# A change to a kernel

A Trainium2 kernel in raw Bass. Each change is traced through the code before it is run; then its result is given, and at the end why.

## The inputs

From the reference program:

~~~python
kernel_name = 'mk_seq_preln_d1_jaxref_r8_62a4be'
~~~

The reference program's inputs, by name, type and shape:

~~~text
L0_attn_hidden_states: float32 [8, 512, 128]
L0_attn_Wq: float32 [128, 1024]
L0_attn_Wk: float32 [128, 1024]
L0_attn_Wv: float32 [128, 1024]
L0_attn_Wo: float32 [1024, 128]
L0_attn_rel_bias: float32 [32, 16]
L0_ffn_keys: float32 [16, 128]
L0_ffn_w1: float32 [16, 512, 128]
L0_ffn_b1: float32 [16, 512]
L0_ffn_w2: float32 [16, 128, 512]
L0_ffn_b2: float32 [16, 128]
L0_ffn_rw: float32 [16, 128]
L0_ffn_rb: float32 [16]
~~~

## The kernel

This version passes the check below. Parts that the changes do not touch are left out, as marked.

~~~python
from contextlib import ExitStack
import concourse.bass as bass
from concourse import mybir
F32 = mybir.dt.float32
F32R = mybir.dt.float32r
BF16 = mybir.dt.bfloat16
U32 = mybir.dt.uint32
I32 = mybir.dt.int32
ALU = mybir.AluOpType
ACT = mybir.ActivationFunctionType
AX = mybir.AxisListType
P = 128
DH = 64
TC = 4
TOP = 4
EPS = 1e-5
BIG = 3.0e38
def layer_kernel(nc, x, wq, wk, wv, wo, rel_bias, onehot, ident, expert_no, before_tok, region, home_row, pad,
                 block_no, upto, seg_row, par_step, experts, b2, keys_t, rw_t, rb, out):
    T, D = x.shape
    S = TC * P
    NB = T // S
    LAST = NB - 1
    NCH = T // P
    H = wq.shape[1] // DH
    NPR = H // 2
# ... lines 27 to 29 left out
    NBUCKET = rel_bias.shape[0]
    ROLL = 2 * S
    STRIP = S + (TC - 1) * P
    NEAR = 3 * P
    FAR = (STRIP - NEAR) // 2
    VW = 2 * P
    TILES = 2 * TC
    CHUNKS = NPR * TILES
    VISITS = NPR * TC
# ... lines 39 to 42 left out
    UN = 8
# ... lines 44 to 49 left out
    assert EARLY <= ((T - S) * TOP - NE * (BLK - 1)) // BLK
    PEEL = 2 * UN
    LAG = 2
# ... lines 53 to 55 left out
    CH_D = TC // 2
# ... lines 57 to 60 left out
    with ExitStack() as ctx:
        def sb(name, shape, dt=F32, stack=ctx):
            return stack.enter_context(nc.sbuf_tensor(name, shape, dt))
        def sem(name):
            return ctx.enter_context(nc.semaphore(name))
        x_all = sb("x_all", [P, NCH, D])
        idn = sb("idn", [P, P])
# ... lines 68 to 71 left out
        rstd = sb("rstd", [P, 2, TC])
# ... lines 73 to 114 left out
        AHEAD = max(0, NE * EW - (H - 1) * STRIP)
        shared = sb("shared", [P, AHEAD + H * STRIP + PROBS])
        strips = shared[:, AHEAD:AHEAD + H * STRIP].rearrange("p (h m) -> p h m", h=H)
        prob = shared[:, AHEAD + H * STRIP:].rearrange("p (c h s) -> p c h s", c=TC, h=2)
# ... lines 119 to 121 left out
        xnt_hi = sb("xnt_hi", [P, S], F32R, attn)
# ... lines 123 to 130 left out
        nmax = sb("nmax", [P, TILES], stack=attn)
        rsum = sb("rsum", [P, TILES], stack=attn)
        rinv = sb("rinv", [P, TILES], stack=attn)
        turned = sb("turned", [P, 2, TC, TC, 2, BK], stack=attn)
        pt_d = sb("pt_d", [P, 2, TC, TC, 2, BK], stack=attn)
        pt_e = sb("pt_e", [P, 2, TC, 2 * P], stack=attn)
# ... lines 137 to 139 left out
        stage.append(pt_e[:].rearrange("p h j q -> p (h j q)")[:, 0:H * DH])
# ... lines 141 to 145 left out
        roll_dram = nc.dram_tensor("roll_dram", [H, ROLL], F32, kind="Internal").ap()
        pt_dram = nc.dram_tensor("pt_dram", [2, 2, P, TC, TC * 2 * BK], F32, kind="Internal").ap()
        xs_dram = nc.dram_tensor("xs_dram", [NE * REGION + BLK, D + 1], F32, kind="Internal").ap()
        y_dram = nc.dram_tensor("y_dram", [TOP * T, D], F32, kind="Internal").ap()
        y_rows = y_dram.rearrange("(n p k c) d -> n p k c d", p=P, k=TOP, c=TC)
        banks = [ctx.enter_context(nc.psum_tensor(f"bank{n}", [P, 512], F32)) for n in range(8)]
        ps_s, ps_t, ps_a, ps_o = banks[0:4], banks[4:6], banks[6], banks[7]
        ld_x0, ld_x1, ld_x, ld_c, ld_w = sem("ld_x0"), sem("ld_x1"), sem("ld_x"), sem("ld_c"), [sem(f"ld_w{n}") for n in "kqv"]
        ld_wo, roll_st, ld_strip = sem("ld_wo"), sem("roll_st"), [sem(f"ld_strip{g}") for g in range(H // TC)]
        ld_r, one_rdy, bf_rdy = sem("ld_r"), sem("one_rdy"), sem("bf_rdy")
        w_hi_rdy, w_lo_rdy = sem("w_hi_rdy"), sem("w_lo_rdy")
        roll_mm, roll_cp = sem("roll_mm"), sem("roll_cp")
        far_mm, far_cp, far_rdy, far_late = sem("far_mm"), sem("far_cp"), sem("far_rdy"), sem("far_late")
        half_rdy = sem("half_rdy")
        st_rdy, mv_rdy, ve_rdy, rstd_rdy, xn_rdy = (sem(n) for n in ("st_rdy", "mv_rdy", "ve_rdy", "rstd_rdy", "xn_rdy"))
        xt_rdy, xhi_rdy, xlo_rdy = sem("xt_rdy"), sem("xhi_rdy"), sem("xlo_rdy")
        k_rdy, q_rdy, v_rdy = sem("k_rdy"), sem("q_rdy"), sem("v_rdy")
# ... lines 163 to 169 stand in the diff
        st2, mv2, ve2, rstd2, xn2 = (sem(n) for n in ("st2", "mv2", "ve2", "rstd2", "xn2"))
        xt2_rdy, xcp_rdy, l_rdy, lg_rdy, top_rdy, idx_rdy = (sem(n) for n in (
            "xt2_rdy", "xcp_rdy", "l_rdy", "lg_rdy", "top_rdy", "idx_rdy"))
        diff_rdy, idxf_rdy, ev_rdy, es_rdy, ei_rdy, wt_rdy = (sem(n) for n in (
            "diff_rdy", "idxf_rdy", "ev_rdy", "es_rdy", "ei_rdy", "wt_rdy"))
        pick_rdy, mask_rdy, rank_rdy, free_rdy, carry_rdy, sel_rdy, slotf_rdy, slot_rdy = (sem(n) for n in (
            "pick_rdy", "mask_rdy", "rank_rdy", "free_rdy", "carry_rdy", "sel_rdy", "slotf_rdy", "slot_rdy"))
        copy_rdy, sent = sem("copy_rdy"), [sem("sent_even"), sem("sent_odd")]
        ld_ex, tab, at_rdy = sem("ld_ex"), sem("tab"), sem("at_rdy")
        def far_strips(a, first, end):
            return strips[:, first:end, a * (FAR + NEAR):a * (FAR + NEAR) + FAR]
        def far_bias(a, first, end):
            return far_sb[:, a, first:end].unsqueeze(2).broadcast_to([P, end - first, FAR])
        def pair_after(b, i, k):
            return divmod(b * NPR + i + k, NPR)
        def before(b, i, k):
            return divmod(b * NPR + i - k, NPR)
        def score_bank(v, hh):
            return ps_s[(2 * v + hh) % 4]
        def route_bank(n):
            return ps_a if n == LAST else ps_t[1]
        def run_steps(step, drain):
            for b in range(NB):
# ... lines 193 to 195 left out
        def exists(b):
            return b >= 0
        def goes_on(b):
            return b <= LAST
# ... lines 200 to 206 left out
        def route_pe(pe, n, stage_no):
            to = route_bank(n)
            if stage_no == 0:
                pe.wait_ge(xn2, (n + 1) * TC)
                for c in range(TC):
                    mm = pe.transpose(to[:, c * P:(c + 1) * P], copies[:, c, 0, 0:D], idn[:])
                mm.then_inc(xt2_rdy, 1)
            elif stage_no == 1:
                pe.wait_ge(xcp_rdy, n + 1)
                for c in range(TC):
                    mm = pe.matmul(to[:, c * NE:(c + 1) * NE], xt[:, c * P:(c + 1) * P], rk[:], start=True, stop=True)
                mm.then_inc(l_rdy, 1)
            else:
# ... lines 220 to 222 left out
                for c in range(TC):
                    mm = pe.matmul(to[:, (c + 1) * NE:(TC + 1) * NE], ones_bf[:],
                                   mask[:, c:c + 1, :].broadcast_to([P, TC - c, NE]),
                                   start=False, stop=True, skip_group_check=True)
                mm.then_inc(rank_rdy, 1)
        SCATTERS = TC * TOP
        SENT = SCATTERS // 2 * 16
        def route_pool(pool, n, stage_no):
            if stage_no == "rstd":
                if n:
                    for parity in range(2):
                        pool.wait_ge(sent[parity], n * SENT)
                    pool.nop(nofuse=True)
                pool.wait_ge(ve2, n + 1)
                pool.tensor_tensor(rstd[:, 1], var_eps[:, 1], minus_half[:], ALU.pow).then_inc(rstd2, 1)
            elif stage_no == "copy":
                pool.wait_ge(xn2, (n + 1) * TC)
                pool.nop(nofuse=True)
                pool.tensor_copy(copies[:, :, 1, 0:D], copies[:, :, 0, 0:D]).then_inc(copy_rdy, 1)
                pool.tensor_copy(copies[:, :, :, D], home_sb[:, bass.ds(n * TC, TC), 0:2]).then_inc(copy_rdy, 1)
            else:
                k, c = stage_no // TC, stage_no % TC
                if stage_no == 0:
                    pool.wait_ge(copy_rdy, n * 4 + 2)
                    pool.wait_ge(slot_rdy, n + 1)
                    pool.nop(nofuse=True)
                if k >= 2 and c == 0:
                    pool.wait_ge(sent[k % 2], n * SENT + SENT // 2)
                    pool.nop(nofuse=True)
                    pool.tensor_copy(copies[:, :, k % 2, D:D + 1], home_sb[:, bass.ds(n * TC, TC), k:k + 1])\
                        .then_inc(copy_rdy, 1)
                    pool.wait_ge(copy_rdy, n * 4 + k + 1)
                    pool.nop(nofuse=True)
                pool.indirect_dma_start(xs_dram, bass.IndirectOffsetOnAxis(
                    ap=slot[:, c * TOP + k:c * TOP + k + 1], axis=0), copies[:, c, k % 2, :], None).then_inc(sent[k % 2], 16)
        def moments_of(dve, n, q, stage_no, st, mv, ve):
# ... lines 259 to 261 left out
            elif stage_no == 1:
# ... lines 263 to 269 left out
        def normalise(dve, n, q, to, ready, done):
            dve.wait_ge(ready, n + 1)
            for c in range(TC):
                dve.tensor_scalar(to[:, c, :], x_all[:, bass.ds(n * TC + c, 1), :], moments[:, q, c, 0:1],
                                  rstd[:, q, c:c + 1], ALU.subtract, ALU.mult).then_inc(done, 1)
        def route_dve(dve, n, stage_no):
# ... lines 276 to 280 left out
            elif stage_no == 3:
                normalise(dve, n, 1, copies[:, :, 0, 0:D], rstd2, xn2)
            elif stage_no == 4:
# ... lines 284 to 286 left out
            elif stage_no == 5:
# ... lines 288 to 291 left out
            elif stage_no == 6:
# ... lines 293 to 298 left out
            elif stage_no == 7:
                dve.wait_ge(idx_rdy, (n + 1) * TC)
                dve.tensor_copy(idxf[:], idx[:, :, 0:TOP]).then_inc(idxf_rdy, 1)
            elif stage_no == 8:
# ... lines 303 to 305 left out
            elif stage_no == 9:
# ... lines 307 to 309 left out
            elif stage_no == 10:
                dve.wait_ge(ev_rdy, n + 1)
                dve.tensor_reduce(esum[:], ev[:], AX.X, ALU.add).then_inc(es_rdy, 1)
            elif stage_no == 11:
                dve.wait_ge(es_rdy, n + 1)
                dve.reciprocal(einv[:], esum[:]).then_inc(ei_rdy, 1)
            elif stage_no == 12:
# ... lines 317 to 319 left out
            elif stage_no == 13:
# ... lines 321 to 323 left out
            elif stage_no == 14:
# ... lines 325 to 329 left out
            elif stage_no == 15:
# ... lines 331 to 337 left out
        def early_table(dve, stage_no):
# ... lines 339 to 347 left out
            elif stage_no == 1:
# ... lines 349 to 353 left out
                dve.tensor_reduce(ends16[:], cum, AX.X, ALU.add).then_inc(tab, 1)
            elif stage_no == 2:
                dve.wait_ge(tab, 6)
                dve.tensor_tensor(past, blkno_sb[:, 0:EARLY].unsqueeze(2).broadcast_to([1, EARLY, NE]),
                                  ends16[:].unsqueeze(1).broadcast_to([1, EARLY, NE]), ALU.is_ge).then_inc(tab, 1)
            elif stage_no == 3:
                dve.wait_ge(tab, 7)
                dve.tensor_reduce(eob[:], past, AX.X, ALU.add).then_inc(tab, 1)
            elif stage_no == 4:
                dve.wait_ge(tab, 8)
                dve.tensor_scalar(par_at[:, 0:EARLY], eob[:], float(NE - 1), float(EW), ALU.min, ALU.mult).then_inc(at_rdy, 1)
                dve.tensor_tensor(past, past, jump16[:].unsqueeze(1).broadcast_to([1, EARLY, NE]), ALU.mult).then_inc(tab, 1)
            else:
                dve.wait_ge(tab, 9)
                dve.tensor_reduce(hops16[:], past, AX.X, ALU.add).then_inc(tab, 1)
                dve.wait_ge(tab, 10)
# ... lines 370 to 389 stand in the diff
        def _(sp):
            sp.dma_start(rb_sb[:], rel_bias).then_inc(ld_c, 16)
            sp.dma_start(onehot_sb, onehot.rearrange("n (a m) -> n a m", a=2)).then_inc(ld_c, 16)
            sp.dma_start(x_all[:, 0:TC, :], x[0:S].rearrange("(n p) d -> p n d", p=P)).then_inc(ld_x0, 16)
            sp.dma_start(idn[:], ident).then_inc(ld_c, 16)
            for n, w in enumerate((wk, wq, wv)):
                sp.dma_start(stage[n], w).then_inc(ld_w[n], 16)
            sp.wait_ge(roll_cp, 2)
            sp.dma_start(roll_dram.rearrange("h (a m) -> h a m", a=2), roll_sb).then_inc(roll_st, 16)
            sp.wait_ge(roll_st, 16)
            def load_strips(g):
                sp.dma_start(strips[:, g * TC:(g + 1) * TC, FAR:FAR + NEAR],
                             bass.AP(roll_dram.tensor, g * TC * ROLL + FAR, [[1, P], [ROLL, TC], [1, NEAR]]))\
                    .then_inc(ld_strip[g], 16)
            def load_expert(e):
                sp.dma_start(params[:, e * EW:e * EW + B2], experts[e]).then_inc(ld_ex, 16)
# ... lines 406 to 434 left out
            def step(b, i):
                turn_weights(b, i)
                n = b * NPR + i + 1
                if 2 <= n < NB:
                    sp.dma_start(x_all[:, n * TC:(n + 1) * TC, :],
                                 x[n * S:(n + 1) * S].rearrange("(n p) d -> p n d", p=P)).then_inc(ld_x, 16)
                if b == LAST:
                    sp.wait_ge(neg_rdy, LAST * CHUNKS + (i + 1) * TILES)
# ... lines 443 to 446 left out
            assert loaded[0] == NE
        @block.gpsimd
        def _(pool):
            pool.memset(minus_half[:], -0.5).then_inc(half_rdy, 1)
            pool.memset(ones[:], 1.0).then_inc(one_rdy, 1)
            pool.memset(ones_bf[:], 1.0).then_inc(one_rdy, 1)
            pool.wait_ge(half_rdy, 1)
            def rsqrt(n):
                pool.wait_ge(ve_rdy, n + 1)
                pool.tensor_tensor(rstd[:, 0], var_eps[:, 0], minus_half[:], ALU.pow).then_inc(rstd_rdy, 1)
            def normalise_probs(b, i, v):
                pool.wait_ge(rinv_rdy, b * VISITS + i * TC + v + 1)
                pool.nop(nofuse=True)
                for hh in range(2):
                    tile = prob[:, v, hh, :]
                    pool.tensor_scalar(tile, tile, rinv[:, 2 * v + hh:2 * v + hh + 1], 1.0, ALU.mult, ALU.mult)\
                        .then_inc(norm_rdy, 1)
# ... lines 464 to 476 stand in the diff
                pool.tensor_copy(far_strips(a, H // 2, H), far_bias(a, H // 2, H)).then_inc(far_late, 1)
            pool.wait_ge(ld_r, LD_R)
            run_steps(step, lambda: None)
        @block.scalar
        def _(act):
            def tokens_hi(n):
                act.wait_ge(xt_rdy, n + 1)
                act.activation(xnt_hi[:], ps_t[1][:], ACT.Copy).then_inc(xhi_rdy, 1)
            def keys_hi(b, i, bank):
                act.wait_ge(k_rdy, b * NPR + i + 1)
                act.activation(k_hi[:, i % 2, :], bank[:], ACT.Copy).then_inc(khi_rdy, 1)
            def queries_hi(b, i, bank):
                act.wait_ge(q_rdy, b * NPR + i + 1)
                act.activation(q_hi[:, i % 2, :], bank[:], ACT.Copy).then_inc(qhi_rdy, 1)
            def values(b, i, bank):
                act.wait_ge(v_rdy, b * NPR + i + 1)
                act.activation(v_sb[:, i // 2 % 2, 2 * (i % 2):2 * (i % 2) + 2, :].rearrange("p c d -> p (c d)"), bank[:],
                               ACT.Copy).then_inc(v_cp, 1)
            def exps(b, i, v, hh):
                n = 2 * v + hh
                act.wait_ge(neg_rdy, b * CHUNKS + TILES * i + n + 1)
                act.activation(prob[:, v, hh, :], prob[:, v, hh, :], ACT.Exp,
                               bias=nmax[:, n:n + 1], scale=-1.0, accum_out=rsum[:, n:n + 1]).then_inc(exp_rdy, 1)
# ... lines 500 to 515 stand in the diff
                    weights_t(*one, 2, 0)
                if (b, i) == (0, 0):
# ... lines 518 to 542 stand in the diff
                act.activation(w_hi[n], stage[n], ACT.Copy).then_inc(w_hi_rdy, 1)
            weights_hi(0)
            weights_hi(1)
            act.wait_ge(far_mm, 1)
            act.activation(far_sb, ps_t[0][:, 0:2 * H].rearrange("p (a h) -> p a h", a=2), ACT.Copy).then_inc(far_cp, 1)
            tokens_hi(0)
            for a in range(2):
                act.wait_ge(roll_mm, a + 1)
                act.activation(roll_sb[:, a, :], ps_s[a][0:H, :], ACT.Copy).then_inc(roll_cp, 1)
            weights_hi(2)
            act.wait_ge(far_cp, 1)
            act.activation(far_strips(0, 0, H // 2), far_bias(0, 0, H // 2), ACT.Copy).then_inc(far_rdy, 1)
            keys_hi(0, 0, ps_s[2])
            queries_hi(0, 0, ps_o)
            run_steps(step, drain)
        @block.vector
        def _(dve):
            def tokens_lo(n):
                dve.wait_ge(xhi_rdy, n + 1)
                dve.tensor_tensor(xnt_lo[:], ps_t[1][:], xnt_hi[:].bitcast(F32), ALU.subtract).then_inc(xlo_rdy, 1)
            def keys_lo(b, i, bank):
                dve.wait_ge(khi_rdy, b * NPR + i + 1)
                dve.tensor_tensor(k_lo[:, i % 2, :], bank[:], k_hi[:, i % 2, :].bitcast(F32), ALU.subtract).then_inc(klo_rdy, 1)
            def queries_lo(b, i, bank):
                dve.wait_ge(qhi_rdy, b * NPR + i + 1)
                dve.tensor_tensor(q_lo[:, i % 2, :], bank[:], q_hi[:, i % 2, :].bitcast(F32), ALU.subtract).then_inc(qlo_rdy, 1)
            def scores(b, i, v, hh):
                n = 2 * v + hh
                if v >= 2 and hh == 0 and (b, i) != (0, 0):
                    dve.wait_ge(t_rdy, (b * NPR + i - 1) * 4 + 2 * (v - 2) + 2)
                dve.wait_ge(s_rdy, b * CHUNKS + TILES * i + n + 1)
                dve.nop(nofuse=True)
                if b == 0 and n == 0:
                    if i % (TC // 2) == 0:
                        dve.wait_ge(ld_strip[2 * i // TC], 16)
                    if i == NPR // 2:
                        dve.wait_ge(far_late, 2)
                    dve.nop(nofuse=True)
                dve.tensor_tensor_reduce(prob[:, v, hh, :], score_bank(v, hh)[:], strips[:, 2 * i + hh, v * P:v * P + S],
                                         -1.0, BIG, ALU.add, ALU.min, nmax[:, n:n + 1]).then_inc(neg_rdy, 1)
# ... lines 583 to 592 stand in the diff
                for hh in range(2):
                    dve.wait_ge(norm_rdy, b * CHUNKS + TILES * i + 2 * v + hh + 1)
                    if hh == 0:
                        dve.nop(nofuse=True)
                    dve.transpose(turned[:, v, :, :, hh, :].rearrange("p k j r -> p j k r"),
                                  prob[:, v, hh, :].rearrange("p (j k c) -> p j k c", k=TC, c=BK)).then_inc(tr_rdy, 1)
            def later_turn(b, i):
                return b * NPR + i > 0
            def residual(b):
                dve.wait_ge(o_rdy, b + 1)
                dve.tensor_tensor(x_all[:, bass.ds(b * TC, TC), :], ps_o[:].rearrange("p (c d) -> p c d", c=TC),
                                  x_all[:, bass.ds(b * TC, TC), :], ALU.add).then_inc(res_rdy, 1)
            def routing_constants(part):
                if part == 0:
                    dve.wait_ge(ld_r, LD_R)
                    dve.tensor_copy(before_bf[:], before_sb).then_inc(bf_rdy, 1)
                    dve.tensor_tensor(keys2[:], keys_sb[:], keys_sb[:], ALU.mult).then_inc(k2_rdy, 1)
                    dve.scalar_tensor_tensor(rk[:], keys_sb[:], 2.0, rw_sb[:], ALU.mult, ALU.add).then_inc(rk_rdy, 1)
# ... lines 611 to 627 stand in the diff
                        dve.wait_ge(ld_x1, 16)
                    if i == NPR - 1:
                        dve.wait_ge(ld_x, 16 * (NB - 2))
                if b < LAST:
# ... lines 632 to 670 stand in the diff
                moments_of(dve, 0, 0, stage_no, st_rdy, mv_rdy, ve_rdy)
            normalise(dve, 0, 0, xn, rstd_rdy, xn_rdy)
            def weights_lo(n):
                dve.wait_ge(w_hi_rdy, n + 1)
                dve.tensor_tensor(w_lo[n], stage[n], w_hi[n].bitcast(F32), ALU.subtract).then_inc(w_lo_rdy, 1)
            weights_lo(0)
            tokens_lo(0)
            weights_lo(1)
            keys_lo(0, 0, ps_s[2])
            queries_lo(0, 0, ps_o)
            dve.wait_ge(far_cp, 1)
            dve.tensor_copy(far_strips(1, 0, H // 2), far_bias(1, 0, H // 2)).then_inc(far_rdy, 1)
            weights_lo(2)
            dve.wait_ge(far_rdy, 2)
            run_steps(step, drain)
        @block.tensor
        def _(pe):
            def tokens_t(n):
                pe.wait_ge(xn_rdy, (n + 1) * TC)
                for c in range(TC):
                    mm = pe.transpose(ps_t[1][:, c * P:(c + 1) * P], xn[:, c, :], idn[:])
                mm.then_inc(xt_rdy, 1)
# ... lines 693 to 702 left out
            def project_v(i, bank):
                cols = slice(i // 2 * VW, (i // 2 + 1) * VW)
                for a in range(2):
                    c = 2 * (i % 2) + a
                    tok = slice(c * P, (c + 1) * P)
                    mm = three(bank[:, a * VW:(a + 1) * VW], xnt_hi[:, tok], xnt_lo[:, tok],
                               w_hi[2][:, cols], w_lo[2][:, cols])
                mm.then_inc(v_rdy, 1)
            def scores(b, i, v):
                done = b * CHUNKS + TILES * i + 2 * v - 2
                if done > 0:
                    pe.wait_ge(neg_rdy, done)
                if v == 0:
                    pe.wait_ge(klo_rdy, b * NPR + i + 1)
                    pe.wait_ge(qlo_rdy, b * NPR + i + 1)
                terms = ((q_lo, k_hi), (q_hi, k_lo), (q_hi, k_hi))
                for m, (q, k) in enumerate(terms):
                    for hh in range(2):
                        rows = slice(DH * hh, DH * hh + DH)
                        mm = pe.matmul(score_bank(v, hh)[:], q[rows, i % 2, v * P:(v + 1) * P], k[rows, i % 2, :],
# ... lines 723 to 747 stand in the diff
                        pe.matmul(ps_a[DH * hh:DH * hh + DH, 2 * P:4 * P], v_sb[:, i // 2 % 2, j, col:col + DH],
                                  pt_e[:, hh, j, :], start=(j == 0), stop=(j == TC - 1))
                for v in range(2):
                    pe.wait_ge(pt_rd[v], 16 * (n + 1))
                for j in range(TC):
                    for hh in range(2):
                        col = (i % 2) * P + DH * hh
                        mm = pe.matmul(ps_a[DH * hh:DH * hh + DH, 0:2 * P], v_sb[:, i // 2 % 2, j, col:col + DH],
                                       pt_d[:, :, :, j, hh, :].rearrange("p v a r -> p (v a) r"),
                                       start=(j == 0), stop=(j == TC - 1))
                mm.then_inc(c_rdy, 1)
            def project_out(b, i):
                pe.wait_ge(c_cp, b * NPR + i + 1)
                if i == 0 and exists(b - 1):
                    pe.wait_ge(res_rdy, b)
                for c in range(TC):
                    mm = pe.matmul(ps_o[:, c * D:(c + 1) * D], ctxt[:, c * P:(c + 1) * P], wo_sb[:, i, :],
                                   start=(i == 0 and c == 0), stop=(i == NPR - 1), skip_group_check=True)
                if i == NPR - 1:
# ... lines 767 to 782 stand in the diff
                    pe.wait_ge(rk_rdy, 1)
                    pe.wait_ge(bf_rdy, 1)
                    pe.wait_ge(lc_rdy, 1)
                if i in ROUTE_PE_MID and exists(b - 1):
                    if ROUTE_PE_MID[i] == 1:
# ... lines 788 to 835 stand in the diff
            for a in range(2):
                pe.matmul(ps_s[a][0:H, :], rb_sb[:], onehot_sb[:, a, :], start=True, stop=True).then_inc(roll_mm, 1)
            for a, m in ((0, 0), (1, ROLL // 2 - 1)):
                mm = pe.matmul(ps_t[0][:, a * H:(a + 1) * H], onehot_sb[:, a, m:m + 1].broadcast_to([NBUCKET, P]), rb_sb[:],
                               start=True, stop=True)
            mm.then_inc(far_mm, 1)
            tokens_t(0)
            pe.wait_ge(xlo_rdy, 1)
            pe.wait_ge(w_lo_rdy, 1)
            project_k(0, ps_s[2])
            pe.wait_ge(w_lo_rdy, 2)
            project_q(0, ps_o)
            pe.wait_ge(roll_cp, 2)
            pe.wait_ge(far_cp, 1)
            run_steps(step, drain)
        phase.close()
# ... lines 852 to 879 left out
        ld_pad = sem("ld_pad")
        ld_tab, tab2, pad_rdy, pads_sent = (sem(n) for n in ("ld_tab", "tab2", "pad_rdy", "pads_sent"))
        ld_xb = [sem(f"ld_xb{j}") for j in range(UN)]
        xbt_rdy, xbhi_rdy, xblo_rdy, w1hi_rdy, w1lo_rdy = (sem(n) for n in (
            "xbt_rdy", "xbhi_rdy", "xblo_rdy", "w1hi_rdy", "w1lo_rdy"))
        hh_rdy, gelu_rdy = sem("hh_rdy"), sem("gelu_rdy")
        y_mm, home_rdy, yb_rdy = sem("y_mm"), sem("home_rdy"), sem("yb_rdy")
        y_sent = [sem(f"y_sent{j}") for j in range(UN)]
        ld_y = [[sem(f"ld_y{a}_{k}") for k in range(TOP)] for a in range(YB)]
        weighed, sum_d, sum_p = sem("weighed"), sem("sum_d"), sem("sum_p")
        st_out = sem("st_out")
        def starts(m, lag):
            return not isinstance(m, int) or m >= lag
        def run_blocks(eng, step, drain, regs=None, table=None, rest=None):
# ... lines 894 to 905 left out
            for first, end in ((PEEL // UN, EARLY // UN), (EARLY // UN, REST)):
                if first == EARLY // UN and rest:
                    rest()
                with eng.Fori(first, end) as it:
# ... lines 910 to 921 left out
        TAIL_POOL = {m: (2 * m - 4, 2 * m - 3) for m in range(2, 2 + SCATTERS // 2)}
# ... lines 923 to 926 left out
        def _(sp):
# ... lines 928 to 952 left out
            def rest():
                sp.wait_ge(at_rdy, 4)
                sp.wait_ge(ld_pad, 16)
                for parity in range(2):
                    sp.wait_ge(sent[parity], NB * SENT)
                sp.wait_ge(pads_sent, NE * 16)
            sp.wait_ge(at_rdy, 2)
            for parity in range(2):
                sp.wait_ge(sent[parity], LAST * SENT)
# ... lines 962 to 969 left out
            for n in range(NB):
# ... lines 971 to 974 left out
                if n + YB < NB:
                    fetch(n + YB)
            sp.wait_ge(st_out, 16 * NB)
        @block.gpsimd
        def _(pool):
            route_pool(pool, LAST, "rstd")
            route_pool(pool, LAST, "copy")
            def step(m, j):
# ... lines 983 to 988 left out
                if isinstance(m, int):
                    for q in TAIL_POOL.get(m, ()):
                        route_pool(pool, LAST, q)
            run_blocks(pool, step, lambda: None)
            for n in range(NB):
                here = x_all[:, n * TC + CH_D:(n + 1) * TC, :]
                for k in range(TOP):
# ... lines 996 to 998 left out
                    pool.tensor_tensor(here, here, yk[:, n % YB, k, CH_D:TC, :], ALU.add).then_inc(sum_p, 1)
        @block.scalar
        def _(act):
# ... lines 1002 to 1004 left out
            at = [act.alloc_register(f"a_at{j}") for j in range(LAG + UN)]
# ... lines 1006 to 1008 left out
            def weights_hi(m, q):
                w = act.snap(at[LAG + q], min_val=0, max_val=(NE - 1) * EW)
                act.activation(w1_hi[:, q % 2, :], params[:, bass.ds(w, F)], ACT.Copy).then_inc(w1hi_rdy, 1)
            def gelu(m, q):
                w = act.snap(at[LAG + q], min_val=0, max_val=(NE - 1) * EW)
# ... lines 1014 to 1018 left out
            def step(m, j):
                turned_hi(m, j)
                weights_hi(m, j)
                if isinstance(m, int) and m in TAIL_ACT:
                    route_act(act, LAST, TAIL_ACT[m])
# ... lines 1024 to 1027 left out
            run_blocks(act, step, drain, at, par_at, lambda: act.wait_ge(at_rdy, 4))
            for n in range(NB):
# ... lines 1030 to 1035 left out
        def _(dve):
            def table(stage_no):
# ... lines 1038 to 1048 left out
                elif stage_no == 1:
# ... lines 1050 to 1058 left out
                elif stage_no == 2:
                    dve.wait_ge(tab2, 8)
                    dve.tensor_reduce(ends[:], cum[:], AX.X, ALU.add).then_inc(tab2, 1)
                elif stage_no == 3:
# ... lines 1063 to 1065 left out
                elif stage_no == 4:
# ... lines 1067 to 1069 left out
                elif stage_no == 5:
                    dve.wait_ge(tab2, 11)
                    dve.tensor_reduce(stepf[:], steps[:], AX.X, ALU.add).then_inc(tab2, 1)
                elif stage_no == 6:
# ... lines 1074 to 1085 left out
            for stage_no in range(4):
                route_dve(dve, LAST, stage_no)
            at = [dve.alloc_register(f"v_at{j}") for j in range(LAG + UN)]
# ... lines 1089 to 1092 left out
            def weights_lo(m, q):
                w = dve.snap(at[LAG + q], min_val=0, max_val=(NE - 1) * EW)
# ... lines 1095 to 1097 left out
            def finish(m, q):
                j = q % UN
                w = dve.snap(at[LAG + q], min_val=0, max_val=(NE - 1) * EW)
# ... lines 1101 to 1106 left out
            def step(m, j):
# ... lines 1108 to 1111 left out
                if isinstance(m, int):
                    for stage_no in TAIL_DVE.get(m, ()):
                        route_dve(dve, LAST, stage_no)
# ... lines 1115 to 1123 left out
            run_blocks(dve, step, drain, at, par_at, lambda: dve.wait_ge(at_rdy, 4))
            for n in range(NB):
                for k in range(TOP):
                    dve.wait_ge(ld_y[n % YB][k], 16 * (n // YB + 1))
                    for c in range(CH_D):
                        if k:
                            dve.wait_ge(sum_d, n * SUM_D + (k - 1) * CH_D + c + 1)
                        here = x_all[:, n * TC + c, :]
                        dve.scalar_tensor_tensor(here, yk[:, n % YB, k, c, :], wt[:, n * TC + c, k:k + 1], here,
                                                 ALU.mult, ALU.add).then_inc(sum_d, 1)
        @block.tensor
        def _(pe):
            pe.wait_ge(ld_ex, LD_EX)
            pe.wait_ge(at_rdy, 2)
            at = [pe.alloc_register(f"p_at{j}") for j in range(LAG + UN)]
            def turn(m, q):
# ... lines 1140 to 1143 left out
                for c in range(BC):
                    mm = pe.transpose(ps_xt[:, c * P:(c + 1) * P], xb[:, j, c, 0:D], idn[:])
                mm.then_inc(xbt_rdy, 1)
            def hidden(m, q):
# ... lines 1148 to 1152 left out
                for f in range(FC):
# ... lines 1154 to 1156 left out
                    mm = pe.matmul(to, w1_hi[:, q % 2, units], hi, start=False, stop=True)
                    if f % BCH == BCH - 1:
                        mm.then_inc(hh_rdy, 1)
            def second(m, q):
                w = pe.snap(at[LAG + q], min_val=0, max_val=(NE - 1) * EW)
# ... lines 1162 to 1164 left out
                for c in range(BC):
                    for f in range(FC):
                        mm = pe.matmul(ps_y[:, c * D:(c + 1) * D], act_h[:, q % 2, f, c * P:(c + 1) * P],
                                       params[:, bass.ds(w + (W2 + f * D), D)], start=(f == 0), stop=(f == FC - 1))
                mm.then_inc(y_mm, 1)
            def step(m, j):
                turn(m, j)
                if isinstance(m, int) and m in TAIL_PE:
                    if TAIL_PE[m] == 2:
                        pe.wait_ge(lg_rdy, NB)
                    route_pe(pe, LAST, TAIL_PE[m])
# ... lines 1176 to 1183 left out
            run_blocks(pe, step, drain, at, par_at, lambda: pe.wait_ge(at_rdy, 4))
_INS = ["x", "wq", "wk", "wv", "wo", "rel_bias", "onehot", "ident", "expert_no", "before_tok", "region", "home_row", "pad",
         "block_no", "upto", "seg_row", "par_step", "experts", "b2", "keys_t", "rw_t", "rb"]
def kernel(**inputs):
# ... lines 1188 to 1193 left out
    B, S, D = hs.shape
    NBUCKET, H = a["L0_attn_rel_bias"].shape
# ... lines 1196 to 1235 left out
~~~

## The check

Each version is built for the chip and then run in the instruction-level simulator with its race detector on. The run must end, and the outputs must be finite and agree with the reference within bounds. A version can fail by a data race, a semaphore race, a deadlock, NaN or inf, wrong values, a read of memory that it has not written, or a refusal by the build. The simulator fills memory that was never written with NaN and refuses most reads of bytes that still belong to an earlier tile.

## Change 1, to the kernel above

~~~diff
--- before.py
+++ after.py
@@ -163,7 +163,7 @@
         khi_rdy, klo_rdy, qhi_rdy, qlo_rdy, v_cp = (sem(n) for n in ("khi_rdy", "klo_rdy", "qhi_rdy", "qlo_rdy", "v_cp"))
         s_rdy, neg_rdy, exp_rdy, rinv_rdy, norm_rdy = (sem(n) for n in
                                                        ("s_rdy", "neg_rdy", "exp_rdy", "rinv_rdy", "norm_rdy"))
-        t_rdy, pt_act, pt_dve = sem("t_rdy"), sem("pt_act"), sem("pt_dve")
+        t_rdy, pt_cp = sem("t_rdy"), sem("pt_cp")
         tr_rdy, pt_wr, pt_rd = sem("tr_rdy"), [sem(f"pt_wr{v}") for v in range(2)], [sem(f"pt_rd{v}") for v in range(2)]
         c_rdy, c_cp, o_rdy, res_rdy = (sem(n) for n in ("c_rdy", "c_cp", "o_rdy", "res_rdy"))
         k2_rdy, kk_rdy, rk_rdy, lc_rdy = sem("k2_rdy"), sem("kk_rdy"), sem("rk_rdy"), sem("lc_rdy")
@@ -370,20 +370,23 @@
                 dve.scalar_tensor_tensor(row_at[:, 0:EARLY], blkno_sb[:, 0:EARLY], float(BLK), hops16[:], ALU.mult, ALU.add)\
                     .then_inc(at_rdy, 1)
         EARLY_TABLE = {5: (0, 1), 6: (2, 3), 7: (4, 5)}
-        ROUTE_DVE = {2: (0, 1, 2), 3: (3,), 4: (5, 6, 7, 8, 9), 5: (15, 16), 6: (10, 11, 12)}
-        ROUTE_DVE_FIRST = {4: (4,), 5: (13, 14)}
+        ROUTE_DVE = {2: (0, 1, 2), 3: (3,), 4: (7, 8, 9), 5: (15, 16)}
+        ROUTE_DVE_LATE = {3: (4, 5, 6), 4: (13, 14), 5: (10, 11, 12)}
         ROUTE_PE = {3: 0}
         ROUTE_PE_MID = {3: 1, 4: 2}
         ROUTE_ACT = {3: 0, 5: 1}
-        ROUTE_POOL = {(2, 0): ("rstd",), (3, 1): ("copy",)}
-        SCATTER_AT = 5 * TC + 1
+        ROUTE_POOL = {(2, 2): ("rstd",), (3, 2): ("copy",)}
+        SCATTER_AT = [(5, 0), (5, 1)] + [(i, v) for i in (6, 7, 8, 9) for v in range(3)] + [(10, 0), (10, 1)]
+        assert len(SCATTER_AT) == SCATTERS and NPR == 8
         def scatters_at(b, i, v):
-            here = i * TC + v - SCATTER_AT
-            for n, at in ((b - 2, here + VISITS), (b - 1, here)):
-                span = VISITS - SCATTER_AT if n == LAST - 1 else VISITS - SCATTER_AT + TC + 2
-                if exists(n) and 0 <= at < span:
-                    for q in range(at * SCATTERS // span, (at + 1) * SCATTERS // span):
-                        yield n, q
+            if 0 <= b - 2 < LAST - 1 and (i + NPR, v) in SCATTER_AT:
+                yield b - 2, SCATTER_AT.index((i + NPR, v))
+            if 0 <= b - 1 < LAST - 1 and (i, v) in SCATTER_AT:
+                yield b - 1, SCATTER_AT.index((i, v))
+            if b == LAST and i >= 5:
+                here, span = (i - 5) * TC + v, (NPR - 5) * TC
+                for q in range(here * SCATTERS // span, (here + 1) * SCATTERS // span):
+                    yield LAST - 1, q
         phase = ctx.enter_context(ExitStack())
         block = phase.enter_context(nc.Block())
         @block.sync
@@ -464,13 +467,13 @@
             def step(b, i):
                 for v in range(TC):
                     normalise_probs(b, i, v)
-                    if (i, v) == (1, 0) and b < LAST:
+                    if (i, v) == (0, 3) and b < LAST:
                         rsqrt(b + 1)
+                    for n, q in scatters_at(b, i, v):
+                        route_pool(pool, n, q)
                     if exists(b - 1):
                         for stage_no in ROUTE_POOL.get((i, v), ()):
                             route_pool(pool, b - 1, stage_no)
-                    for n, q in scatters_at(b, i, v):
-                        route_pool(pool, n, q)
             rsqrt(0)
             pool.wait_ge(far_cp, 1)
             for a in range(2):
@@ -500,16 +503,16 @@
             def weights_t(b, i, v, hh):
                 act.wait_ge(t_rdy, (b * NPR + i) * 4 + 2 * (v - 2) + hh + 1)
                 act.activation(pt_e[:, hh, :, (v - 2) * P:(v - 1) * P], ps_t[hh][:].rearrange("p (j q) -> p j q", j=TC), ACT.Copy)\
-                    .then_inc(pt_act, 1)
+                    .then_inc(pt_cp, 1)
             def context(b, i):
                 act.wait_ge(c_rdy, b * NPR + i + 1)
                 act.activation(ctxt[:, ::-1], ps_a[:], ACT.Copy).then_inc(c_cp, 1)
             def step(b, i):
                 one, two, up = before(b, i, 1), before(b, i, 2), pair_after(b, i, 1)
+                if exists(two[0]):
+                    context(*two)
                 if i == NPR - 1 and b < LAST:
                     tokens_hi(b + 1)
-                if exists(two[0]):
-                    context(*two)
                 exps(b, i, 0, 0)
                 exps(b, i, 0, 1)
                 if exists(one[0]):
@@ -518,25 +521,27 @@
                     values(0, 0, ps_t[1])
                 if goes_on(up[0]):
                     values(*up, ps_a)
-                exps(b, i, 1, 0)
                 if exists(one[0]):
+                    weights_t(*one, 2, 1)
                     weights_t(*one, 3, 0)
-                exps(b, i, 1, 1)
                 if goes_on(up[0]):
                     queries_hi(*up, ps_a)
-                    keys_hi(*up, ps_t[0])
                 if exists(one[0]):
                     weights_t(*one, 3, 1)
+                if goes_on(up[0]):
+                    keys_hi(*up, ps_t[0])
+                exps(b, i, 1, 0)
                 if i in ROUTE_ACT and exists(b - 1):
                     route_act(act, b - 1, ROUTE_ACT[i])
+                exps(b, i, 1, 1)
                 for v in (2, 3):
                     for hh in range(2):
                         exps(b, i, v, hh)
             def drain():
                 context(LAST, NPR - 2)
-                weights_t(LAST, NPR - 1, 2, 0)
-                weights_t(LAST, NPR - 1, 3, 0)
-                weights_t(LAST, NPR - 1, 3, 1)
+                for v in (2, 3):
+                    for hh in range(2):
+                        weights_t(LAST, NPR - 1, v, hh)
                 context(LAST, NPR - 1)
             def weights_hi(n):
                 act.wait_ge(ld_w[n], 16)
@@ -583,10 +588,6 @@
             def reciprocal(b, i, v):
                 dve.wait_ge(exp_rdy, b * CHUNKS + TILES * i + 2 * v + 2)
                 dve.reciprocal(rinv[:, 2 * v:2 * v + 2], rsum[:, 2 * v:2 * v + 2]).then_inc(rinv_rdy, 1)
-            def weights_t(b, i, v, hh):
-                dve.wait_ge(t_rdy, (b * NPR + i) * 4 + 2 * (v - 2) + hh + 1)
-                dve.tensor_copy(pt_e[:, hh, :, (v - 2) * P:(v - 1) * P], ps_t[hh][:].rearrange("p (j q) -> p j q", j=TC))\
-                    .then_inc(pt_dve, 1)
             def turn_blocks(b, i, v):
                 if later_turn(b, i):
                     dve.wait_ge(pt_wr[v], 64 * (b * NPR + i))
@@ -611,17 +612,7 @@
                 else:
                     dve.wait_ge(kk_rdy, 1)
                     dve.tensor_tensor(lconst[:], lrow[:], ps_t[1][:, 0:NE], ALU.subtract).then_inc(lc_rdy, 1)
-            def first(b, i):
-                if i == NPR - 1 and b < LAST:
-                    tokens_lo(b + 1)
-                if (b, i) == (0, 2):
-                    routing_constants(1)
-                if exists(b - 1):
-                    for stage_no in ROUTE_DVE_FIRST.get(i, ()):
-                        route_dve(dve, b - 1, stage_no)
             def extras(b, i):
-                if i == 1 and exists(b - 1):
-                    residual(b - 1)
                 if b == 0:
                     if i == 0:
                         routing_constants(0)
@@ -632,39 +623,46 @@
                     if i == 0:
                         for stage_no in range(3):
                             moments_of(dve, b + 1, 0, stage_no, st_rdy, mv_rdy, ve_rdy)
-                    if i == 5:
+                    if i == 6:
                         normalise(dve, b + 1, 0, xn, rstd_rdy, xn_rdy)
+                    if i == NPR - 1:
+                        tokens_lo(b + 1)
                 if exists(b - 1):
                     for stage_no in ROUTE_DVE.get(i, ()):
+                        route_dve(dve, b - 1, stage_no)
+            def late_extras(b, i):
+                if (b, i) == (0, 1):
+                    routing_constants(1)
+                if exists(b - 1):
+                    if i == 1:
+                        residual(b - 1)
+                    for stage_no in ROUTE_DVE_LATE.get(i, ()):
                         route_dve(dve, b - 1, stage_no)
                 if b == LAST:
                     for stage_no in EARLY_TABLE.get(i, ()):
                         early_table(dve, stage_no)
             def step(b, i):
-                one, up = before(b, i, 1), pair_after(b, i, 1)
-                first(b, i)
+                up = pair_after(b, i, 1)
                 scores(b, i, 0, 0)
                 scores(b, i, 0, 1)
+                extras(b, i)
+                reciprocal(b, i, 0)
                 scores(b, i, 1, 0)
                 scores(b, i, 1, 1)
-                reciprocal(b, i, 0)
-                if exists(one[0]):
-                    weights_t(*one, 2, 1)
-                extras(b, i)
                 turn_blocks(b, i, 0)
-                reciprocal(b, i, 1)
                 if goes_on(up[0]):
                     queries_lo(*up, ps_a)
                     keys_lo(*up, ps_t[0])
                 scores(b, i, 2, 0)
+                reciprocal(b, i, 1)
                 scores(b, i, 2, 1)
+                scores(b, i, 3, 0)
                 turn_blocks(b, i, 1)
-                scores(b, i, 3, 0)
                 scores(b, i, 3, 1)
                 reciprocal(b, i, 2)
+                late_extras(b, i)
                 reciprocal(b, i, 3)
             def drain():
-                weights_t(LAST, NPR - 1, 2, 1)
                 residual(LAST)
             dve.wait_ge(ld_x0, 16)
             for stage_no in range(3):
@@ -723,25 +721,21 @@
                                        start=(m == 0), stop=(m == 2))
                         if m == 2:
                             mm.then_inc(s_rdy, 1)
-            def weights_t(b, i, v):
+            def weights_t(b, i, v, hh):
                 n = b * NPR + i
-                for hh in range(2):
-                    pe.wait_ge(norm_rdy, b * CHUNKS + TILES * i + 2 * v + hh + 1)
-                    if v == 3 and hh == 0:
-                        pe.wait_ge(pt_act, 3 * n + 1)
-                    elif v == 3:
-                        pe.wait_ge(pt_dve, n + 1)
-                    elif hh == 0:
-                        pe.wait_ge(klo_rdy, min(n + 2, NB * NPR))
-                    else:
-                        aside_taken(b, i)
-                    for j in range(TC):
-                        mm = pe.transpose(ps_t[hh][:, j * P:(j + 1) * P], prob[:, v, hh, j * P:(j + 1) * P], idn[:])
-                    mm.then_inc(t_rdy, 1)
+                pe.wait_ge(norm_rdy, TILES * n + 2 * v + hh + 1)
+                if v == 3:
+                    pe.wait_ge(pt_cp, 4 * n + hh + 1)
+                elif hh == 0:
+                    pe.wait_ge(klo_rdy, min(n + 2, NB * NPR))
+                else:
+                    aside_taken(b, i)
+                for j in range(TC):
+                    mm = pe.transpose(ps_t[hh][:, j * P:(j + 1) * P], prob[:, v, hh, j * P:(j + 1) * P], idn[:])
+                mm.then_inc(t_rdy, 1)
             def weigh(b, i):
                 n = b * NPR + i
-                pe.wait_ge(pt_act, 3 * n + 3)
-                pe.wait_ge(pt_dve, n + 1)
+                pe.wait_ge(pt_cp, 4 * n + 4)
                 for j in range(TC):
                     for hh in range(2):
                         col = (i % 2) * P + DH * hh
@@ -767,16 +761,19 @@
                     mm.then_inc(o_rdy, 1)
             def aside(b, i):
                 if i in ROUTE_PE and exists(b - 1):
-                    pe.wait_ge(pt_act, 3 * (b * NPR + i))
+                    pe.wait_ge(pt_cp, 4 * (b * NPR + i))
                     route_pe(pe, b - 1, ROUTE_PE[i])
             def aside_mid(b, i):
                 if (b, i) == (0, 1):
+                    pe.wait_ge(pt_cp, 4)
                     pe.wait_ge(one_rdy, 2)
                     pe.wait_ge(k2_rdy, 1)
                     pe.matmul(ps_t[1][:, 0:NE], ones[:], keys2[:], start=True, stop=True).then_inc(kk_rdy, 1)
                 if i in ROUTE_PE_MID and exists(b - 1):
+                    pe.wait_ge(pt_cp, 4 * (b * NPR + i))
                     route_pe(pe, b - 1, ROUTE_PE_MID[i])
                 if i == 6 and b < LAST:
+                    pe.wait_ge(pt_cp, 4 * (b * NPR + i))
                     tokens_t(b + 1)
             def aside_taken(b, i):
                 if (b, i) == (0, 1):
@@ -788,48 +785,50 @@
                         pe.wait_ge(lg_rdy, b)
                     else:
                         pe.wait_ge(carry_rdy, b)
-                if i == 6 and b < LAST:
-                    pe.wait_ge(xlo_rdy, b + 2)
             def step(b, i):
                 one, two, up = before(b, i, 1), before(b, i, 2), pair_after(b, i, 1)
                 n = b * NPR + i
                 scores(b, i, 0)
                 scores(b, i, 1)
                 if exists(one[0]):
-                    weights_t(*one, 2)
+                    weights_t(*one, 2, 0)
                 if n == 0:
                     pe.wait_ge(w_lo_rdy, 3)
                     project_v(0, ps_t[1])
-                if goes_on(up[0]):
-                    if exists(two[0]):
-                        pe.wait_ge(c_cp, n - 1)
-                    project_v(up[1], ps_a)
                 if n == 2:
                     pe.wait_ge(ld_wo, 16)
                 if exists(two[0]):
                     project_out(*two)
+                if goes_on(up[0]):
+                    if up[0] > b:
+                        pe.wait_ge(xlo_rdy, up[0] + 1)
+                    project_v(up[1], ps_a)
                 if exists(one[0]):
-                    weights_t(*one, 3)
+                    weights_t(*one, 2, 1)
+                    weights_t(*one, 3, 0)
                 if goes_on(up[0]):
                     pe.wait_ge(v_cp, n + 2)
                     project_q(up[1], ps_a)
+                if exists(one[0]):
+                    weights_t(*one, 3, 1)
+                if goes_on(up[0]):
                     if exists(one[0]):
-                        pe.wait_ge(pt_act, 3 * n - 1)
+                        pe.wait_ge(pt_cp, 4 * n - 1)
                     project_k(up[1], ps_t[0])
                 aside(b, i)
                 scores(b, i, 2)
                 scores(b, i, 3)
+                aside_mid(b, i)
                 if exists(one[0]):
                     if goes_on(up[0]):
                         pe.wait_ge(qlo_rdy, n + 2)
-                    else:
-                        pe.wait_ge(c_cp, n - 1)
                     weigh(*one)
-                aside_mid(b, i)
             def drain():
-                weights_t(LAST, NPR - 1, 2)
+                weights_t(LAST, NPR - 1, 2, 0)
                 project_out(LAST, NPR - 2)
-                weights_t(LAST, NPR - 1, 3)
+                weights_t(LAST, NPR - 1, 2, 1)
+                weights_t(LAST, NPR - 1, 3, 0)
+                weights_t(LAST, NPR - 1, 3, 1)
                 weigh(LAST, NPR - 1)
                 project_out(LAST, NPR - 1)
             pe.wait_ge(ld_c, 48)
~~~

### Trace

Step 1. Hunks in order.
- `pt_act`, `pt_dve` become one `pt_cp`.
- Routing tables: DVE stages are split into early and late, Pool stages move to (2,2) and (3,2), and `SCATTER_AT` becomes a list.
- Pool step: `rsqrt` moves to (0,3), and scatters go before the routing stages.
- ACT: `context` precedes `tokens_hi`; ACT now copies all four `pt_e` pieces; exps (1,0) and (1,1) move after the projections.
- DVE: its `weights_t` and `first` go; `late_extras` is new; scores, reciprocals and turns are reordered.
- PE: `weights_t` works per half; waits on ps_t and ps_a change; `project_out` precedes `project_v`; `aside_mid` precedes `weigh`.

Step 2. `pt_cp` arithmetic. With p=n-1, PE issues (2,0),(2,1),(3,0),(3,1) for pair p, and ACT copies in that order, waiting for t_rdy 4p+1 to 4p+4. PE (3,0) rewrites ps_t[0] after `4 * n + hh + 1` = 4p+1, which is the (2,0) copy. (3,1) waits 4p+2, the copy of ps_t[1]. `project_k` waits 4n-1 = 4p+3, the (3,0) copy of ps_t[0]. `weigh` waits 4p+4. For n=1 these are 1, 2, 3, 4. ACT alone increments it, so no other engine's count can meet a wait. All match.

Step 3. ps_t[0] across steps: does (2,0) overwrite keys still being read? It waits `klo_rdy` p+2 = n+1, the keys made in step n-1. In the drain, min(...) caps this at NB*NPR. Ordered.

Step 4. ps_t[1] users.
- At n=0 `project_v(0, ps_t[1])` is followed by v_cp 2, which covers its read.
- (0,1) `aside_mid` waits pt_cp 4, then kk; DVE reads it in `late_extras(0,1)`. The next writer is `weights_t((0,1),2,1)`, whose `aside_taken` waits `lc_rdy`.
- Routing at i=3: `aside` waits 4n, all copies of pair p. `aside_mid` waits xcp_rdy before overwriting. Step 4's (2,1) has one=(b,3), waiting `lg_rdy` b.
- Routing at i=4: step 5's (2,1) waits `carry_rdy` b. Stage bodies 13 and 14 are left out; their relative order has not changed.
- i=6: `tokens_t(b+1)` follows pt_cp 4n. The `xlo_rdy` wait removed from `aside_taken` now stands before `project_v` when `up[0] > b`: it is b+2, and it precedes (2,1). The old protection is therefore kept.

Step 5. ps_a. The wait `c_cp, n - 1` before `project_v` is gone. `project_out(*two)` now comes first and waits `c_cp` (n-2)+1 = n-1. At n=2 that is 1. At n=1 no weigh has run; the former user is queries of pair 1, and `scores(b,i,0)` waits qlo_rdy 2. `project_q` waits v_cp n+2, and `weigh` waits qlo_rdy n+2. On the final step there is no up, and the same `project_out` covers the removed else branch. In the drain, `project_out(LAST, 6)` waits for its context copy before `weigh(LAST, 7)`. Closed.

Step 6. Buffers ACT writes. `context(*two)` waits c_rdy n-1, so weigh(n-2) is finished before pt_e is rewritten. It also comes after project_out(n-3), which reads `ctxt`, because PE matmuls complete in program order. `values(up)` may reuse the v_sb half of pairs n-3 and n-2, both weighed by c_rdy n-1. `xnt_hi` is rewritten after xt_rdy, which PE gives after step 6's projections. Step 7 projects the next block only after xlo_rdy. pt_e also aliases a weight stage: its first write at n=1 follows PE's w_lo_rdy 3 wait through t_rdy.

Step 7. DVE storage. prob v=2 is overwritten after t_rdy 4p+2, v=3 after 4p+4; both PE waits carry Pool's norm_rdy, which also frees nmax and rinv there. For v=0,1, `turn_blocks` waited norm_rdy, and its reads come before the DVE scores whose neg_rdy PE waits for ahead of the next step's scores 0 and 1, whose s_rdy DVE waits for before it overwrites. reciprocal(v) waits exp_rdy 2v+2 within the step; v=1 comes before turn_blocks 1. Banks: scores v=2 uses 0,1 after neg_rdy +2; v=3 uses 2,3 after +4. DVE issues those scores first.

Step 8. Deadlock, ordinary step: ACT delays exp(1,0) until keys_hi. Does PE need anything from it before project_k? PE needs the previous step's norm_rdy, from Pool, and c_cp, v_cp and pt_cp, all from ACT work ahead of exp(1,0). DVE's turn 0 needs only exps 0 and Pool's normalise 0. Then queries_lo and keys_lo precede scores(2,0). PE's `weigh` needs qlo, already given. No cycle.

Step 9. Deadlock, routing at b≥1.
- i=1: late residual waits o_rdy b, from PE `project_out(b-1,7)` in that same step; PE's res_rdy wait is only in step 2.
- i=2: extras 0,1,2 feed Pool "rstd" at (2,2).
- i=3: extras gives xn2; PE `aside` gives xt2; ACT copies after exp(1,0), PE `aside_mid` gives l_rdy, DVE late takes stage 4. DVE reaches scores(3,1) because PE issued scores(3) before `aside_mid`.
- i=4: extras 7,8,9 precede PE stage 2; late 13,14 take the rank.
- i=5: extras 15,16, then ACT stage 1, then late 10,11,12. `diff` comes from step 4 or earlier.
- i=7: ACT context and tokens_hi, DVE tokens_lo after scores 0, then PE project_v. PE has already issued scores(0) and scores(1). Acyclic.

Step 10. `rsqrt(b+1)` at (0,3) waits for moments from extras(0). `normalise` is at i=6, before PE's aside_mid(6). An earlier reader of xn, tokens_t(b), finished long before and is ordered by xt_rdy, xhi_rdy and tokens_lo; for b≥1 the later reader of the same bytes, the matmuls on xt in aside_mid(3), is ordered by l_rdy, which DVE waits for in stage 4.

Step 11. Scatter count: 2 + 4*3 + 2 = 16 = SCATTERS. Entries with i=8,9,10 land in the following block at (0,0..2), (1,0..2), (2,0), (2,1). "rstd" at (2,2) waits sent n*SENT; all 16 are issued before it, so copies and slot are free. The first scatter at (5,0) waits slot_rdy; DVE extras(5) precede the reciprocal Pool has just waited for. For LAST-1: span 12, q from 0 to 15 once each; the other branches exclude that n. Half of SENT is 64 = 4 scatters × 16, matching k=2 and k=3.

Step 12. SP's `turn_weights` lies in left-out lines; any use of an old name there cannot be seen. `NPR == 8` agrees with the i=6 then NPR-1 scheme already in place. pt_d's protection is likewise not printed, but its consumer `weigh` still waits pt_rd and signals c_rdy.

Step 13. No fault was found. The riskiest new access is `project_v` on ps_a without its own c_cp wait, closed by `pe.wait_ge(c_cp, b * NPR + i + 1)` in `project_out(*two)`. Next is `weights_t(2,1)` over tokens in ps_t[1], closed by the moved `xlo_rdy` wait. The forecast is a pass.

Verdict before the run: it passes the check (chance of passing: 87 in 100).

### Result

The version passed the check. It also gave the right result on a Trainium2 chip.

## Why change 1 passed

A near version failed with a data race:

~~~text
RaceCondition: Single-core race (core 0)
READ(xnt_hi) without proper synchronization with prior op WRITE(xnt_hi) which is Activation instruction #119, but this READ is only synchronized with Activation instructions through #118.
Prior Instruction I-2984 : ACT Activation wait:S[xt_rdy]>=2 out=[dt.float32r@xnt_hi_set:[[512, 128], [1, 512]]] in=[dt.float32@bank5_set:[[512, 128], [1, 512]], 0, 1, 0] func=ActivationFunctionType.Copy  update:S[xhi_rdy]++1
[cut]
~~~

From that version to this one:

~~~diff
--- before.py
+++ after.py
@@ -786,6 +786,4 @@
                     else:
                         pe.wait_ge(carry_rdy, b)
-                if i == 6 and b < LAST:
-                    pe.wait_ge(xlo_rdy, b + 2)
             def step(b, i):
                 one, two, up = before(b, i, 1), before(b, i, 2), pair_after(b, i, 1)
@@ -803,4 +801,6 @@
                     project_out(*two)
                 if goes_on(up[0]):
+                    if up[0] > b:
+                        pe.wait_ge(xlo_rdy, up[0] + 1)
                     project_v(up[1], ps_a)
                 if exists(one[0]):
~~~

The weak place is `project_v` for the next block at i = 7. It reads `xnt_hi` and `xnt_lo`, which ACT and DVE rewrite in that same step. Here `if up[0] > b:` then `pe.wait_ge(xlo_rdy, up[0] + 1)` stands before the read. DVE's `tokens_lo` increments `xlo_rdy` only after waiting on `xhi_rdy`, so one wait covers both buffers.

In the near version the wait `b + 2` sat in `aside_taken`, under `if i == 6`. That runs from `weights_t(*one, 2, 1)` in step 7, after `project_v(up[1], ps_a)`. The message's unordered write waits `xt_rdy` >= 2 and increments `xhi_rdy`: it is `tokens_hi(1)`, Activation #119. The reader is not named; likely it is PE's `project_v` in step (0, 7). The "through #118" fits: `project_out(*two)` waits `c_cp` for the `context(*two)` copy, which ACT now issues directly before `tokens_hi`.

The deciding rule comes from the code and the message: a wait protects nothing that its engine issued before it. At (0, 7) both versions wait for the value 2; only the position differs. The same wait still precedes the transposes that overwrite `ps_t[1]`.

The trace in hindsight. The forecast was right. Step 6 decided it: "Step 7 projects the next block only after xlo_rdy", with step 4 placing that wait before (2,1).
Step 8 is false in "DVE's turn 0 needs only exps 0 and Pool's normalise 0": `turn_blocks` also waits `pt_wr[v]` at 64 * (b * NPR + i) once b * NPR + i > 0, and SP's part is not printed.
Step 13 put `project_v` on ps_a first and tied the moved wait to ps_t[1]; the near run shows that its critical duty is the `xnt_hi` read.
Steps 4, 9 and 12 rest partly on left-out route stages and on `turn_weights`; the pass settles those doubts for the check, and the right result on the chip agrees.

To carry over. When an operation is moved earlier in an engine's stream, list every buffer that it reads and check that the wait for each producer still stands before it, including waits hidden in helpers called later in the same step.
